# A change to a kernel

A Trainium2 kernel in Tile. Each change is traced through the code before it is run; then its result is given, and at the end why.

## The inputs

The reference program's inputs, by name, type and shape:

~~~text
x: float32 [32, 512, 256]
adj: float32 [512, 512]
L0_gnn_W1: float32 [512, 256]
L0_gnn_b1: float32 [256]
L0_gnn_W2: float32 [256, 1]
L0_gnn_b2: float32 [1]
L0_gnn_Wa: float32 [256, 256]
L0_gnn_ba: float32 [256]
L0_gnn_Wm: float32 [256, 256]
L0_gnn_bm: float32 [256]
L0_gnn_beta1: float32 []
L0_gnn_beta2: float32 []
L0_gnn_beta3: float32 []
L1_gnn_W: float32 [256, 256]
L1_gnn_b: float32 [256]
L2_gnn_W1: float32 [256, 256]
L2_gnn_W2: float32 [256]
L2_gnn_b2: float32 [1]
L2_gnn_bias2: float32 [256]
L3_gnn_W1: float32 [512, 256]
L3_gnn_b1: float32 [256]
L3_gnn_W2: float32 [256, 1]
L3_gnn_b2: float32 [1]
L3_gnn_Wa: float32 [256, 256]
L3_gnn_ba: float32 [256]
L3_gnn_Wm: float32 [256, 256]
L3_gnn_bm: float32 [256]
L3_gnn_beta1: float32 []
L3_gnn_beta2: float32 []
L3_gnn_beta3: float32 []
~~~

## The kernel

This version passes the check below. Parts that the changes do not touch are left out, as marked.

~~~python
from contextlib import ExitStack
import concourse.bass as bass
import concourse.tile as tile
from concourse import mybir
from concourse.masks import make_identity
from concourse._compat import with_exitstack
F32 = mybir.dt.float32
BF16 = mybir.dt.bfloat16
I32 = mybir.dt.int32
AF = mybir.ActivationFunctionType
ALU = mybir.AluOpType
AX = mybir.AxisListType
PSUM = bass.MemoryType.PSUM
P = 128
N = 512
D = 256
NC = N // P
DC = D // P
G = 32
NB = 4
HALF = NC // 2 * P
K = 2
PANELS = 9
LINES = PANELS * P
CELLS = HALF * N
ITEMS = 2 * PANELS * K
GROUP = NB * D
def mm(nc, out, pairs):
    for n, (lhsT, rhs) in enumerate(pairs):
        nc.tensor.matmul(out, lhsT, rhs, start=(n == 0), stop=(n == len(pairs) - 1))
class Model:
    def __init__(self, ctx, tc, a):
        nc = self.nc = tc.nc
        self.tc, self.a = tc, a
        const = self.const = ctx.enter_context(tc.tile_pool(name="const", bufs=1))
        self.ident = const.tile([P, P], F32, name="ident")
        make_identity(nc, self.ident)
        self.off = const.tile([P, P], F32, name="off")
        nc.vector.tensor_scalar(self.off, self.ident, -1.0, 1.0, ALU.mult, ALU.add)
        self.ones_row = const.tile([1, P], F32, name="ones_row")
        nc.vector.memset(self.ones_row, 1.0)
        self.adj = const.tile([P, NC, N], F32, name="adj")
        for c in range(NC):
            nc.sync.dma_start(self.adj[:, c, :], a["adj"][c * P : (c + 1) * P, :])
        with tc.tile_pool(name="temp", bufs=1) as self.temp:
            self.g0 = self.gnn_weights("L0_gnn")
            self.g3 = self.gnn_weights("L3_gnn")
        self.others()
    def bcast(self, name, n, pool=None):
        t = (pool or self.const).tile([P, n], F32, name=f"bc_{name}")
        self.nc.gpsimd.dma_start(t, self.a[name].partition_broadcast(P))
        return t
    def load(self, name, shape, view, pool=None):
        t = (pool or self.const).tile(shape, F32, name=f"w_{name}")
        self.nc.scalar.dma_start(t, view)
        return t
    def column(self, name):
        t = self.const.tile([P, DC, 1], F32, name=f"col_{name}")
        self.nc.gpsimd.dma_start(t, self.a[name].rearrange("(c p o) -> p c o", p=P, o=1))
        return t
    def gnn_weights(self, L):
        nc, a, const = self.nc, self.a, self.const
        w = {"L": L}
        w["W1"] = self.load(f"{L}_W1", [P, 2 * DC, D], a[f"{L}_W1"].rearrange("(c p) k -> p c k", p=P))
        w["b1bc"] = self.bcast(f"{L}_b1", D)
        w["W2bc"] = const.tile([P, D], F32, name=f"{L}_W2bc")
        nc.gpsimd.dma_start(w["W2bc"], a[f"{L}_W2"].rearrange("k o -> (k o)").partition_broadcast(P))
        w["b2"] = self.bcast(f"{L}_b2", 1)
        w["nb2"] = const.tile([P, 1], F32, name=f"{L}_nb2")
        nc.vector.tensor_scalar(w["nb2"], w["b2"], -1.0, None, ALU.mult)
        beta = {n: self.bcast(f"{L}_beta{n}", 1) for n in (1, 2, 3)}
        w["beta1"] = beta[1]
        w["bcol"] = const.tile([P, DC, 1], F32, name=f"{L}_bcol")
        w["bbc"] = const.tile([P, D], F32, name=f"{L}_bbc")
        for key, n, bias in (("Wa", 2, "ba"), ("Wm", 3, "bm")):
            t = self.load(f"{L}_{key}", [P, DC, D], a[f"{L}_{key}"].rearrange("(c p) e -> p c e", p=P))
            nc.vector.tensor_scalar(t, t, beta[n], None, ALU.mult)
            w[key] = t
            col, bc = self.column(f"{L}_{bias}"), self.bcast(f"{L}_{bias}", D, self.temp)
            if n == 2:
                nc.vector.tensor_scalar(w["bcol"], col, beta[n], None, ALU.mult)
                nc.vector.tensor_scalar(w["bbc"], bc, beta[n], None, ALU.mult)
            else:
                nc.vector.scalar_tensor_tensor(w["bcol"], col, beta[n], w["bcol"], ALU.mult, ALU.add)
                nc.vector.scalar_tensor_tensor(w["bbc"], bc, beta[n], w["bbc"], ALU.mult, ALU.add)
        return w
    def others(self):
# ... lines 88 to 92 left out
        self.twob2 = const.tile([P, 1], F32, name="twob2")
        nc.vector.tensor_scalar(self.twob2, b2, 2.0, None, ALU.mult)
        self.WT_1 = const.tile([P, DC, D], F32, name="WT_1")
        self.WT_2 = const.tile([P, DC, D + 1], F32, name="WT_2")
        self.q_bc = const.tile([P, DC, P], F32, name="q_bc")
        self.adjT_dram = self.tc.dram_tile([P, NC, N], F32, name="adjT_dram")
        with self.tc.tile_pool(name="prep", bufs=2, space=PSUM) as prep, self.tc.tile_pool(name="raw", bufs=1) as raw:
            adjT = raw.tile([P, NC, N], F32, name="adjT")
            W1_1 = self.load("L1_gnn_W", [P, DC, D], a["L1_gnn_W"].rearrange("(c p) d -> p c d", p=P), raw)
            W1_2 = self.load("L2_gnn_W1", [P, DC, D], a["L2_gnn_W1"].rearrange("(c p) i -> p c i", p=P), raw)
            for c in range(NC):
                pt = prep.tile([P, N], F32, name="pt")
# ... lines 105 to 108 left out
            for src, dst in ((W1_1, self.WT_1), (W1_2, self.WT_2)):
                for c in range(DC):
                    pt = prep.tile([P, N], F32, name="pt")
# ... lines 112 to 114 left out
            for c in range(DC):
                pq = prep.tile([P, 1], F32, name="pq")
# ... lines 117 to 119 left out
class Counts:
    def __init__(self, ctx, m):
        nc, tc, const = m.nc, m.tc, m.const
        self.lines = const.tile([P, NC], F32, name="lines")
        self.diag = const.tile([P, NC], F32, name="diag")
        self.excess = const.tile([1, 1], I32, name="excess")
        with tc.tile_pool(name="c_sb", bufs=2) as sb, tc.tile_pool(name="c_ps", bufs=1, space=PSUM) as ps:
            ones_col = sb.tile([P, 1], F32, name="ones_col")
            nc.vector.memset(ones_col, 1.0)
            count = sb.tile([P, NC], F32, name="count")
            for c in range(NC):
                cs = slice(c * P, (c + 1) * P)
                mask = sb.tile([P, N], F32, name="mask")
                junk = sb.tile([P, P], F32, name="djunk")
# ... lines 134 to 141 left out
            pc = ps.tile([1, NC], F32, name="pc")
            nc.tensor.matmul(pc, ones_col, self.lines, start=True, stop=True)
            half = sb.tile([1, 2], F32, name="half")
            nc.vector.tensor_reduce(half, pc.rearrange("p (h c) -> p h c", h=2), AX.X, ALU.add)
            most = sb.tile([1, 1], F32, name="most")
            nc.vector.tensor_reduce(most, half, AX.X, ALU.max)
            nc.vector.tensor_scalar(self.excess, most, float(-LINES), None, ALU.add)
class Edges:
    def __init__(self, ctx, m, counts, cells):
        nc, tc = m.nc, m.tc
        const = ctx.enter_context(tc.tile_pool(name="edges", bufs=1))
        self.iu = const.tile([P, 2 * PANELS], I32, name="iu")
        self.iv, self.cell = (const.tile([P, ITEMS], I32, name=n) for n in ("iv", "cell"))
        self.value = const.tile([P, ITEMS], F32, name="value")
        self.own = const.tile([P, NC], I32, name="own")
# ... lines 157 to 159 left out
        with ExitStack() as sub:
            one = sub.enter_context(tc.tile_pool(name="e_one", bufs=1))
            tmp = sub.enter_context(tc.tile_pool(name="e_tmp", bufs=4))
            ps = sub.enter_context(tc.tile_pool(name="e_ps", bufs=2, space=PSUM))
            def sheet(name, n=ITEMS, dtype=F32):
                return one.tile([P, n], dtype, name=name)
# ... lines 166 to 172 left out
            upto = one.tile([P, NC, N], BF16, name="upto")
# ... lines 174 to 179 left out
            adjT = one.tile([P, NC, N], F32, name="adjT")
            nc.sync.dma_start(adjT, m.adjT_dram)
            maskT = one.tile([P, NC, N], BF16, name="maskT")
            rows = one.tile([P, NC, 2, N], F32, name="rows")
            first, base, end = sheet("first", NC), sheet("base", NC), sheet("end", NC)
            pb = ps.tile([P, NC], F32, name="pb")
# ... lines 186 to 197 left out
            full = one.tile([P, NC, LINES], BF16, name="full")
            for c in range(NC):
                pr = ps.tile([P, N], F32, name="pr")
# ... lines 201 to 204 left out
            pu = ps.tile([P, 2 * PANELS], F32, name="pu")
# ... lines 206 to 208 left out
            u, node = sheet("u", 2 * PANELS), sheet("node", 2 * PANELS)
            nc.vector.tensor_scalar(u, pu, float(HALF - 1), None, ALU.min)
            nc.vector.tensor_copy(node, u)
            nc.vector.tensor_scalar(node[:, 1::2], u[:, 1::2], float(HALF), None, ALU.add)
            inode = sheet("inode", 2 * PANELS, I32)
            nc.vector.tensor_copy(inode, node)
            nc.vector.tensor_scalar(self.iu, node, 2.0, None, ALU.mult)
            there, v, t = sheet("there"), sheet("v"), sheet("t")
            nc.vector.tensor_scalar(t, slot, 1.0, None, ALU.add)
            for k in range(ITEMS):
                at = slice(k, k + 1)
                if k % K == 0:
                    got = tmp.tile([P, 2 * N], F32, name="got")
                    index = bass.IndirectOffsetOnAxis(ap=inode[:, k // K : k // K + 1], axis=0)
                    nc.gpsimd.indirect_dma_start(out=got, out_offset=None, in_=lists, in_offset=index)
                rank, adj = got[:, 0:N], got[:, N:]
                junk = tmp.tile([P, N], F32, name="junk", bufs=2)
                nc.vector.scalar_tensor_tensor(
                    junk, rank, t[:, at], adj, ALU.is_equal, ALU.mult, accum_out=self.value[:, at]
                )
                nc.vector.scalar_tensor_tensor(junk, rank, slot[:, at], ones, ALU.is_le, ALU.mult, accum_out=v[:, at])
            nc.vector.tensor_scalar(there, v, float(N), None, ALU.is_lt)
            nc.vector.tensor_scalar(v, v, float(N - 1), None, ALU.min)
            nc.vector.tensor_scalar(self.iv, v, 2.0, 1.0, ALU.mult, ALU.add)
            by_panel = "p (a k) -> p a k"
            nc.vector.tensor_scalar(u, u, float(N), None, ALU.mult)
            nc.vector.tensor_tensor(
                t.rearrange(by_panel, k=K),
                v.rearrange(by_panel, k=K),
                u.unsqueeze(2).to_broadcast([P, 2 * PANELS, K]),
                ALU.add,
            )
            nc.vector.tensor_scalar(slot, slot, float(CELLS), None, ALU.add)
            nc.vector.tensor_tensor(t, t, slot, ALU.subtract)
            nc.vector.tensor_tensor(t, t, there, ALU.mult)
            nc.vector.tensor_tensor(self.cell, t, slot, ALU.add)
            zero = one.tile([P, CELLS * NB // P], F32, name="zero")
            nc.gpsimd.memset(zero, 0.0)
            for c in cells:
                nc.scalar.dma_start(c[0:CELLS, :].rearrange("(p a) b -> p (a b)", p=P), zero)
class Group:
    def __init__(self, sp, w, name):
        self.w = w
        self.table = sp.dram.tile([2 * N, GROUP], F32, name=f"table_{name}")
        self.cells = sp.cells[name[0]]
        self.s = sp.grp.tile([P, ITEMS, NB], F32, name=f"s{name[0]}")
        self.self_s = sp.grp.tile([P, NC, NB], F32, name=f"self_s{name[0]}")
def by_two(t, n=2):
    return t.rearrange("p (c d) -> p c d", c=n)
class Sparse:
    def __init__(self, ctx, m, counts, xr, outr, B):
        self.m, self.nc, self.tc, self.counts = m, m.nc, m.tc, counts
        tc = m.tc
        self.xr, self.outr = xr, outr
        pool = lambda n, b, **k: ctx.enter_context(tc.tile_pool(name=n, bufs=b, **k))
        self.dram = pool("dram", 1, space=bass.MemoryType.DRAM)
        self.cells = {
            k: [self.dram.tile([CELLS + LINES * K, NB], F32, name=f"cells_{k}{q}") for q in range(2)] for k in "03"
        }
        self.e = Edges(ctx, m, counts, self.cells["0"] + self.cells["3"])
        self.adjT = pool("adjT1", 1).tile([P, NC, N], F32, name="adjT")
        m.nc.sync.dma_start(self.adjT, m.adjT_dram)
        self.grp = pool("grp", 3)
        self.act, self.small, self.gath = pool("act", 1), pool("small", 2), pool("gath", 6)
        self.ps = pool("ps", 8, space=PSUM)
        self.x2s = self.dram.tile([B, P, NC, D], F32, name="x2s")
    def psum(self):
        return self.ps.tile([P, N], F32, name="pst", tag="pst")
    def weave(self, streams):
        order = []
        for k, (_, n, a, b) in enumerate(streams):
            order += [(a + (b - a) * (j + 0.5) / n, k, j) for j in range(n)]
        for _, k, _ in sorted(order):
            next(streams[k][0], None)
        for g, _, _, _ in streams:
            for _ in g:
                raise AssertionError("more pieces than told")
    def turned(self, h, name, tag=None):
        nc = self.nc
        hT = self.act.tile([P, DC, N], F32, name=name, tag=tag or name)
        for c in range(DC):
            pt = self.psum()
            for r in range(NC):
                nc.tensor.transpose(pt[:, r * P : (r + 1) * P], h[:, r, c * P : (c + 1) * P], self.m.ident)
            nc.scalar.copy(hT[:, c, :], pt)
        return hT
    def pre(self, g, b, hT):
        nc, w = self.nc, g.w
        rows = g.table.rearrange("(c p k) (b d) -> p c k b d", p=P, k=2, b=NB)
        for c in range(NC):
            cs = slice(c * P, (c + 1) * P)
            pp = self.psum()
            mm(nc, pp, [(hT[:, d, cs], w["W1"][:, d::DC, :]) for d in range(DC)])
            puv = self.small.tile([P, 2, D], F32, name="puv")
            nc.vector.tensor_tensor(puv[:, 0, :], pp[:, 0:D], w["b1bc"], ALU.add)
            nc.scalar.copy(puv[:, 1, :], pp[:, D:])
            nc.sync.dma_start(rows[:, c, :, b, :], puv)
            both = self.small.tile([P, D], F32, name="both", bufs=1)
            nc.gpsimd.tensor_tensor(both, puv[:, 0, :], puv[:, 1, :], ALU.add)
            nc.vector.scalar_tensor_tensor(
                both, both, 0.0, w["W2bc"], ALU.max, ALU.mult, accum_out=g.self_s[:, c, b : b + 1]
            )
            yield
    def sigmoid(self, w, t):
        nc = self.nc
        nc.scalar.activation(t, t, AF.Exp, bias=w["nb2"], scale=-1.0)
        nc.vector.tensor_scalar(t, t, 1.0, None, ALU.add)
        nc.vector.reciprocal(t, t)
    def put(self, g, half, at, s):
        self.nc.gpsimd.indirect_dma_start(
            out=g.cells[half], out_offset=bass.IndirectOffsetOnAxis(ap=at, axis=0), in_=s, in_offset=None
        )
    def fetch(self, rows, g, at):
        self.nc.gpsimd.indirect_dma_start(
            out=rows, out_offset=None, in_=g.table, in_offset=bass.IndirectOffsetOnAxis(ap=at, axis=0)
        )
    def edges(self, g):
        nc, e, w = self.nc, self.e, g.w
        flat = "p c b -> p (c b)"
        self.sigmoid(w, g.self_s.rearrange(flat))
        diag = self.counts.diag.unsqueeze(2).to_broadcast([P, NC, NB])
        nc.vector.tensor_tensor(g.self_s, g.self_s, diag, ALU.mult)
        ready = [(c // 2, e.own[:, c : c + 1], g.self_s[:, c, :]) for c in (0, 2, 1, 3)]
        done = 0
        for k in range(ITEMS):
            if k % K == 0:
                mine = self.gath.tile([P, GROUP], F32, name="mine", bufs=2)
                self.fetch(mine, g, e.iu[:, k // K : k // K + 1])
            rows = self.gath.tile([P, GROUP], F32, name="rows")
            self.fetch(rows, g, e.iv[:, k : k + 1])
            if ready and k > 2:
                self.put(g, *ready.pop(0))
            nc.vector.tensor_tensor(rows, rows, mine, ALU.add)
            for b in range(NB):
                part = rows[:, b * D : (b + 1) * D]
                at = g.s[:, k, b : b + 1]
                nc.vector.scalar_tensor_tensor(part, part, 0.0, w["W2bc"], ALU.max, ALU.mult, accum_out=at)
            if k % 4 == 3 or k == ITEMS - 1:
                ks = slice(done, k + 1)
                self.sigmoid(w, g.s[:, ks, :].rearrange(flat))
                value = e.value[:, ks].unsqueeze(2).to_broadcast([P, k + 1 - done, NB])
                nc.vector.tensor_tensor(g.s[:, ks, :], g.s[:, ks, :], value, ALU.mult)
                ready += [(j // K % 2, e.cell[:, j : j + 1], g.s[:, j, :]) for j in range(done, k + 1)]
                done = k + 1
            yield
        for r in ready:
            self.put(g, *r)
        yield
    def load(self, g, layer):
        tiles = []
        for c in range(NC):
            t = self.act.tile([P, N, NB], F32, name=f"SA{layer}", bufs=NC)
            cells = g.cells[c // 2][c % 2 * P * N : (c % 2 + 1) * P * N, :]
            self.nc.sync.dma_start(t.rearrange("p v b -> p (v b)"), cells.rearrange("(p v) b -> p (v b)", p=P))
            tiles.append(t)
        return tiles
    def gnn(self, g, h, hT, layer):
        nc, m, w = self.nc, self.m, g.w
        hWa = self.act.tile([P, NC, D], F32, name=f"hWa{layer}")
        for c in range(0, NC, 2):
            pp = self.psum()
            for k in range(2):
                cs = slice((c + k) * P, (c + k + 1) * P)
                mm(nc, pp[:, k * D : (k + 1) * D], [(hT[:, d, cs], w["Wa"][:, d, :]) for d in range(DC)])
            nc.scalar.copy(hWa[:, c : c + 2, :], by_two(pp))
            yield
        mhT = self.act.tile([P, DC, N], F32, name=f"mhT{layer}")
        for c in range(DC):
            pm = self.psum()
            mm(nc, pm, [(h[:, r, c * P : (c + 1) * P], m.adj[:, r, :]) for r in range(NC)])
            nc.vector.tensor_tensor(mhT[:, c, :], pm, hT[:, c, :], ALU.mult)
            yield
        self.out = hWa, mhT
    def first(self, g, i):
        for b in range(NB):
            h = self.act.tile([P, NC, D], F32, name="h0", tag="h")
            self.nc.sync.dma_start(h, self.xr[i + b])
            hT = self.turned(h, "hT0", "hT")
            yield
            yield from self.pre(g, b, hT)
    def middle(self, g0, g3, i):
        SA = self.load(g0, 0)
        for b in range(NB):
            yield from self.middle_one(g0, g3, b, i + b, SA)
    def middle_one(self, g0, g3, b, i, SA):
        nc, m, w = self.nc, self.m, g0.w
        act, small, psum = self.act, self.small, self.psum
        h = act.tile([P, NC, D], F32, name="h1")
        nc.sync.dma_start(h, self.xr[i])
        hT = self.turned(h, "hT1")
        yield
        yield from self.gnn(g0, h, hT, 0)
        hWa, mhT = self.out
        flat = act.tile([P, NC, N], F32, name="flat", tag="eT")
        for r in range(NC):
            nc.scalar.copy(flat[:, r, :], SA[r][:, :, b])
        zT = hT
        for c in range(DC):
            cs = slice(c * P, (c + 1) * P)
            pz = psum()
            pairs = [(w["Wm"][:, d, cs], mhT[:, d, :]) for d in range(DC)]
            mm(nc, pz, pairs + [(hWa[:, r, cs], flat[:, r, :]) for r in range(NC)])
            nc.scalar.activation(zT[:, c, :], hT[:, c, :], AF.Identity, bias=w["bcol"][:, c, :], scale=w["beta1"])
            nc.vector.tensor_tensor(zT[:, c, :], zT[:, c, :], pz, ALU.add)
            yield
        zW = act.tile([P, NC, D], F32, name="zW", tag="hWa0")
        for c in range(0, NC, 2):
            pw = psum()
            for k in range(2):
                cs = slice((c + k) * P, (c + k + 1) * P)
                mm(nc, pw[:, k * D : (k + 1) * D], [(zT[:, d, cs], m.WT_1[:, d, :]) for d in range(DC)])
            nc.scalar.copy(zW[:, c : c + 2, :], by_two(pw))
            yield
        yT = act.tile([P, DC, N], F32, name="yT")
        for c in range(DC):
            py = psum()
            mm(nc, py, [(zW[:, r, c * P : (c + 1) * P], self.adjT[:, r, :]) for r in range(NC)])
            nc.scalar.activation(yT[:, c, :], py, AF.Relu, bias=m.b_1[:, c, :])
            nc.vector.tensor_tensor(yT[:, c, :], yT[:, c, :], zT[:, c, :], ALU.add)
            yield
        f1 = small.tile([P, N], F32, name="f1", bufs=1)
        pf = psum()
        mm(nc, pf, [(m.q_bc[:, c, :], yT[:, c, :]) for c in range(DC)])
        nc.scalar.copy(f1, pf)
        feats = act.tile([P, NC, D], F32, name="feats", tag="mhT0")
        eT = act.tile([P, NC, N], F32, name="eT")
        yield
        for ic in range(NC):
            pn = psum()
            mm(nc, pn[:, 0 : D + 1], [(yT[:, r, ic * P : (ic + 1) * P], m.WT_2[:, r, :]) for r in range(DC)])
            nc.scalar.copy(feats[:, ic, :], pn[:, 0:D])
            fcol = small.tile([P, 1], F32, name="fcol", bufs=4)
            nc.vector.tensor_scalar(fcol, pn[:, D : D + 1], m.twob2, None, ALU.add)
            t = small.tile([P, N], F32, name="logit")
            nc.scalar.activation(t, f1, AF.Identity, bias=fcol)
            nc.vector.scalar_tensor_tensor(t, t, 0.01, t, ALU.mult, ALU.max)
            mx = small.tile([P, 1], F32, name="mx", bufs=4)
            nc.vector.tensor_tensor_reduce(t, t, m.adj[:, ic, :], 1.0, -3.0e38, ALU.add, ALU.max, mx)
            nmx = small.tile([P, 1], F32, name="nmx", bufs=4)
            nc.vector.tensor_scalar(nmx, mx, -1.0, None, ALU.mult)
            total = small.tile([P, 1], F32, name="total", bufs=4)
            ex = small.tile([P, N], F32, name="ex", bufs=3)
            nc.scalar.activation(ex, t, AF.Exp, bias=nmx, accum_out=total)
            rs = small.tile([P, 1], F32, name="rs", bufs=4)
            nc.vector.reciprocal(rs, total)
            nc.vector.tensor_scalar(ex, ex, rs, None, ALU.mult)
            yield
            if ic:
                self.put_back(eT, ic - 1, last)
                yield
            last = ex
        self.put_back(eT, NC - 1, last)
        yield
        xT = yT
        for c in range(DC):
            cs = slice(c * P, (c + 1) * P)
            pv = psum()
            mm(nc, pv, [(feats[:, jc, cs], eT[:, jc, :]) for jc in range(NC)])
            nc.vector.scalar_tensor_tensor(xT[:, c, :], pv, m.bias2[:, c, :], yT[:, c, :], ALU.add, ALU.add)
            yield
        yield from self.pre(g3, b, xT)
        x2 = act.tile([P, NC, D], F32, name="x2", tag="hT1")
        for c in range(0, NC, 2):
            pt = psum()
            for k in range(2):
                for d in range(DC):
                    at = k * D + d * P
                    nc.tensor.transpose(pt[:, at : at + P], xT[:, d, (c + k) * P : (c + k + 1) * P], m.ident)
            nc.scalar.copy(x2[:, c : c + 2, :], by_two(pt))
            yield
        nc.sync.dma_start(self.x2s[i], x2)
    def put_back(self, eT, ic, ex):
        nc = self.nc
        pt = self.psum()
        for jc in range(NC):
            js = slice(jc * P, (jc + 1) * P)
            nc.tensor.transpose(pt[:, js], ex[:, js], self.m.ident)
        nc.scalar.copy(eT[:, :, ic * P : (ic + 1) * P], by_two(pt, NC))
    def last(self, g, i):
        nc, w = self.nc, g.w
        SA = self.load(g, 3)
        for b in range(NB):
            h = self.act.tile([P, NC, D], F32, name="h3", tag="h")
            nc.sync.dma_start(h, self.x2s[i + b])
            hT = self.turned(h, "hT3", "hT")
            yield
            yield from self.gnn(g, h, hT, 3)
            hWa, mhT = self.out
            o = h
            for c in range(NC):
                nc.vector.scalar_tensor_tensor(o[:, c, :], h[:, c, :], w["beta1"], w["bbc"], ALU.mult, ALU.add)
            for c in range(0, NC, 2):
                pz = self.psum()
                for k in range(2):
                    cs = slice((c + k) * P, (c + k + 1) * P)
                    pairs = [(mhT[:, d, cs], w["Wm"][:, d, :]) for d in range(DC)]
                    mm(nc, pz[:, k * D : (k + 1) * D], pairs + [(SA[r][:, cs, b], hWa[:, r, :]) for r in range(NC)])
                nc.vector.tensor_tensor(o[:, c : c + 2, :], by_two(pz), o[:, c : c + 2, :], ALU.add)
                yield
            nc.sync.dma_start(self.outr[i + b], o)
FIRST, MIDDLE, LAST, EDGES = NB * 5, NB * 29, NB * 7, ITEMS + 1
@with_exitstack
def sparse_path(ctx, m, counts, xr, outr, B):
    sp = Sparse(ctx, m, counts, xr, outr, B)
    streams = []
    for t in range(B // NB):
        g0, g3 = Group(sp, m.g0, f"0_{t}"), Group(sp, m.g3, f"3_{t}")
        streams += [
            (sp.first(g0, t * NB), FIRST, t - 0.78 - 0.7 * (t == 1), t - 0.52 - 0.7 * (t == 1)),
            (sp.edges(g0), EDGES, t - 0.5, t - 0.02),
            (sp.middle(g0, g3, t * NB), MIDDLE, t, t + 1.0),
            (sp.edges(g3), EDGES, t + 1.0, t + 1.48),
            (sp.last(g3, t * NB), LAST, t + 1.52, t + 2.2),
        ]
    sp.weave(streams)
@with_exitstack
def dense_path(ctx, m, xr, outr, B):
    nc, tc, a = m.nc, m.tc, m.a
    keep = ctx.enter_context(tc.tile_pool(name="keep", bufs=1))
    act = ctx.enter_context(tc.tile_pool(name="dact", bufs=1))
    hidp = ctx.enter_context(tc.tile_pool(name="hid", bufs=4))
    small = ctx.enter_context(tc.tile_pool(name="dsmall", bufs=2))
    ps_s = ctx.enter_context(tc.tile_pool(name="ps_s", bufs=2, space=PSUM))
    ps = ctx.enter_context(tc.tile_pool(name="dps", bufs=5, space=PSUM))
    def psum(n=N):
        t = ps.tile([P, N], F32, name="dpst", tag="dpst")
        return t[:, 0:n]
    adjT = keep.tile([P, NC, N], F32, name="adjT")
    nc.sync.dma_start(adjT, m.adjT_dram)
    weights = []
    for w in (m.g0, m.g3):
        w = dict(w)
        L = w["L"]
        slide = keep.tile([P, DC, 2 * G - 1], F32, name=f"{L}_slide")
        nc.vector.memset(slide, 0.0)
        w2 = keep.tile([P, DC, 1], F32, name=f"{L}_w2")
        nc.gpsimd.dma_start(w2, a[f"{L}_W2"].rearrange("(c p) o -> p c o", p=P))
        nc.vector.tensor_copy(slide[:, :, G - 1 : G], w2)
        w["slide"] = slide
        b1 = keep.tile([P, DC, 1], F32, name=f"{L}_b1c")
        nc.gpsimd.dma_start(b1, a[f"{L}_b1"].rearrange("(c p o) -> p c o", p=P, o=1))
        w["b1"] = b1
        weights.append(w)
    g0, g3 = weights
    b_1 = keep.tile([1, D], F32, name="row_b_1")
    nc.gpsimd.dma_start(b_1, a["L1_gnn_b"].partition_broadcast(1))
    bias2 = keep.tile([P, D], F32, name="bc_bias2")
    nc.gpsimd.dma_start(bias2, a["L2_gnn_bias2"].partition_broadcast(P))
    def transposed(src, name):
        t = act.tile([P, DC, N], F32, name=name, tag="srcT", bufs=2)
        for c in range(DC):
            pt = psum()
            for r in range(NC):
                nc.tensor.transpose(pt[:, r * P : (r + 1) * P], src[:, r, c * P : (c + 1) * P], m.ident)
            nc.vector.tensor_copy(t[:, c, :], pt)
        return t
    def gnn(h, w, dest):
        hT = transposed(h, "dhT")
        puT = act.tile([P, DC, N], F32, name="puT")
        pvT = act.tile([P, DC, N], F32, name="pvT")
        for kc in range(DC):
            ks = slice(kc * P, (kc + 1) * P)
            pu = psum()
            mm(nc, pu, [(w["W1"][:, c, ks], hT[:, c, :]) for c in range(DC)])
            nc.scalar.activation(puT[:, kc, :], pu, AF.Identity, bias=w["b1"][:, kc, :])
            pv = psum()
            mm(nc, pv, [(w["W1"][:, DC + c, ks], hT[:, c, :]) for c in range(DC)])
            nc.vector.tensor_copy(pvT[:, kc, :], pv)
        mT = act.tile([P, DC, N], F32, name="mT")
        for c in range(DC):
            pm = psum()
            mm(nc, pm, [(h[:, r, c * P : (c + 1) * P], m.adj[:, r, :]) for r in range(NC)])
            nc.vector.tensor_tensor(mT[:, c, :], pm, hT[:, c, :], ALU.mult)
        SA = act.tile([P, NC, N], F32, name="dSA")
        turn = 0
        for uc in range(NC):
            s = ps_s.tile([P, N], F32, name="ds")
            for t in range(G):
                for kc in range(DC):
                    hid = hidp.tile([P, P // G, N], F32, name="hid")
                    for j in range(P // G):
                        u = uc * P + j * G + t
                        scalar = puT[:, kc, u : u + 1]
                        if turn % 3 == 2:
                            nc.scalar.activation(hid[:, j, :], pvT[:, kc, :], AF.Relu, bias=scalar)
                        else:
                            nc.vector.tensor_scalar(hid[:, j, :], pvT[:, kc, :], scalar, 0.0, ALU.add, ALU.max)
                        turn += 1
                    for j in range(P // G):
                        nc.tensor.matmul(
                            s[j * G : (j + 1) * G, :],
                            w["slide"][:, kc, G - 1 - t : 2 * G - 1 - t],
                            hid[:, j, :],
                            start=(t == 0 and kc == 0),
                            stop=(t == G - 1 and kc == DC - 1),
                        )
            nc.scalar.activation(SA[:, uc, :], s, AF.Sigmoid, bias=w["b2"])
            nc.vector.tensor_tensor(SA[:, uc, :], SA[:, uc, :], m.adj[:, uc, :], ALU.mult)
        aT = act.tile([P, DC, N], F32, name="aT")
        for c in range(DC):
            pa = psum()
            mm(nc, pa, [(h[:, r, c * P : (c + 1) * P], SA[:, r, :]) for r in range(NC)])
            nc.vector.tensor_copy(aT[:, c, :], pa)
        for vc in range(NC):
            vs = slice(vc * P, (vc + 1) * P)
            pz = psum(D)
            mm(
                nc,
                pz,
                [(aT[:, c, vs], w["Wa"][:, c, :]) for c in range(DC)]
                + [(mT[:, c, vs], w["Wm"][:, c, :]) for c in range(DC)]
                + [(m.ones_row, w["bbc"][0:1, :])],
            )
            nc.vector.scalar_tensor_tensor(dest(vc), h[:, vc, :], w["beta1"], pz, ALU.mult, ALU.add)
    def layer1(z):
        msgT = act.tile([P, DC, N], F32, name="msgT")
# ... lines 625 to 628 left out
        y = act.tile([P, NC, D], F32, name="y")
        for ic in range(NC):
# ... lines 631 to 638 left out
    def layer2(y):
        yT = transposed(y, "dyT")
        f1 = act.tile([P, N], F32, name="df1")
# ... lines 642 to 644 left out
        feats = act.tile([P, NC, D + 1], F32, name="dfeats")
        fcol = act.tile([P, NC, 1], F32, name="dfcol")
        yb = act.tile([P, NC, D], F32, name="dyb")
# ... lines 648 to 654 left out
        o = act.tile([P, NC, D], F32, name="dx2")
        for ic in range(NC):
            t = small.tile([P, N], F32, name="dlogit")
            nc.vector.tensor_scalar(t, f1, fcol[:, ic, :], None, ALU.add)
            l = small.tile([P, N], F32, name="dleaky")
            nc.vector.scalar_tensor_tensor(l, t, 0.01, t, ALU.mult, ALU.max)
            nc.vector.tensor_tensor(l, l, m.adj[:, ic, :], ALU.add)
            mx = small.tile([P, 1], F32, name="dmx")
            nc.vector.tensor_reduce(mx, l, AX.X, ALU.max)
            nmx = small.tile([P, 1], F32, name="dnmx")
            nc.vector.tensor_scalar(nmx, mx, -1.0, None, ALU.mult)
            ex = small.tile([P, N], F32, name="dex")
# ... lines 667 to 671 left out
            eT = small.tile([P, N], F32, name="deT")
# ... lines 673 to 675 left out
            rs = small.tile([P, 1], F32, name="drs")
# ... lines 677 to 679 left out
    with tc.For_i(0, B, 1) as i:
        h = act.tile([P, NC, D], F32, name="dh")
        nc.sync.dma_start(h, xr[bass.ds(i, 1)].rearrange("b p c d -> p (b c) d"))
        z = act.tile([P, NC, D], F32, name="dz")
        gnn(h, g0, lambda vc: z[:, vc, :])
        x2 = layer2(layer1(z))
        o = act.tile([P, NC, D], F32, name="do")
# ... lines 687 to 689 left out
def adj_seq_kernel(ctx: ExitStack, tc: tile.TileContext, a: dict, out: bass.AP):
    nc = tc.nc
    x = a["x"]
    B = x.shape[0]
    xr = x.rearrange("b (c p) d -> b p c d", p=P)
    outr = out.rearrange("b (c p) d -> b p c d", p=P)
    m = Model(ctx, tc, a)
    counts = Counts(ctx, m)
# ... lines 698 to 702 left out
_GNN = ["W1", "b1", "W2", "b2", "Wa", "ba", "Wm", "bm", "beta1", "beta2", "beta3"]
_INS = (
# ... lines 705 to 709 left out
_OUT = ((32, 512, 256), "float32")
def kernel(**inputs):
# ... lines 712 to 718 left out
    for name in _INS:
        v = _np.ascontiguousarray(_np.atleast_1d(inputs[name]))
        arrays[f"in_{name}_dram"] = v
        args[name] = nc.dram_tensor(f"in_{name}_dram", v.shape, _mybir.dt.from_np(v.dtype), kind="ExternalInput").ap()
    shape, dtype = _OUT
    out = nc.dram_tensor("out_0_dram", shape, _mybir.dt.from_np(_np.dtype(dtype)), kind="ExternalOutput").ap()
# ... lines 725 to 729 left out
~~~

## The check

Each version is built for the chip and then run in the instruction-level simulator with its race detector on. The run must end, and the outputs must be finite and agree with the reference within bounds. A version can fail by a data race, a semaphore race, a deadlock, NaN or inf, wrong values, a read of memory that it has not written, or a refusal by the build. The simulator fills memory that was never written with NaN and refuses most reads of bytes that still belong to an earlier tile. Tile gives a tile its slot at its first write; tiles of one tag take their slots in the order in which the code first writes them, while other ready work may be reordered; a deadlock over slots is found when the kernel is built.

## Change 1, to the kernel above

~~~diff
--- before.py
+++ after.py
@@ -20,6 +20,7 @@
 NB = 4
 HALF = NC // 2 * P
 K = 2
+LEAD = 2
 PANELS = 9
 LINES = PANELS * P
 CELLS = HALF * N
@@ -269,8 +270,9 @@
         self.adjT = pool("adjT1", 1).tile([P, NC, N], F32, name="adjT")
         m.nc.sync.dma_start(self.adjT, m.adjT_dram)
         self.grp = pool("grp", 3)
-        self.act, self.small, self.gath = pool("act", 1), pool("small", 2), pool("gath", 6)
+        self.act, self.small, self.gath = pool("act", 1), pool("small", 2), pool("gath", 5)
         self.ps = pool("ps", 8, space=PSUM)
+        self.later = []
         self.x2s = self.dram.tile([B, P, NC, D], F32, name="x2s")
     def psum(self):
         return self.ps.tile([P, N], F32, name="pst", tag="pst")
@@ -295,25 +297,39 @@
     def pre(self, g, b, hT):
         nc, w = self.nc, g.w
         rows = g.table.rearrange("(c p k) (b d) -> p c k b d", p=P, k=2, b=NB)
+        behind = None
+        def finish(c, puv):
+            nc.sync.dma_start(rows[:, c, :, b, :], puv)
+            both = self.small.tile([P, D], F32, name="both", bufs=1)
+            nc.gpsimd.tensor_tensor(both, puv[:, 0, :], puv[:, 1, :], ALU.add)
+            return both, g.self_s[:, c, b : b + 1]
+        def dot(both, to):
+            nc.vector.scalar_tensor_tensor(both, both, 0.0, w["W2bc"], ALU.max, ALU.mult, accum_out=to)
         for c in range(NC):
             cs = slice(c * P, (c + 1) * P)
             pp = self.psum()
             mm(nc, pp, [(hT[:, d, cs], w["W1"][:, d::DC, :]) for d in range(DC)])
-            puv = self.small.tile([P, 2, D], F32, name="puv")
+            puv = self.small.tile([P, 2, D], F32, name="puv", bufs=3)
             nc.vector.tensor_tensor(puv[:, 0, :], pp[:, 0:D], w["b1bc"], ALU.add)
             nc.scalar.copy(puv[:, 1, :], pp[:, D:])
-            nc.sync.dma_start(rows[:, c, :, b, :], puv)
-            both = self.small.tile([P, D], F32, name="both", bufs=1)
-            nc.gpsimd.tensor_tensor(both, puv[:, 0, :], puv[:, 1, :], ALU.add)
-            nc.vector.scalar_tensor_tensor(
-                both, both, 0.0, w["W2bc"], ALU.max, ALU.mult, accum_out=g.self_s[:, c, b : b + 1]
-            )
-            yield
-    def sigmoid(self, w, t):
-        nc = self.nc
-        nc.scalar.activation(t, t, AF.Exp, bias=w["nb2"], scale=-1.0)
-        nc.vector.tensor_scalar(t, t, 1.0, None, ALU.add)
-        nc.vector.reciprocal(t, t)
+            for f in self.later:
+                f()
+            self.later = []
+            if behind:
+                both = finish(*behind)
+                self.later.append(lambda both=both: dot(*both))
+            behind = c, puv
+            yield
+        self.later.append(lambda: dot(*finish(*behind)))
+    def settle(self):
+        for f in self.later:
+            f()
+        self.later = []
+    def exp_of(self, w, t):
+        self.nc.scalar.activation(t, t, AF.Exp, bias=w["nb2"], scale=-1.0)
+    def sigmoid_of(self, t):
+        self.nc.vector.tensor_scalar(t, t, 1.0, None, ALU.add)
+        self.nc.vector.reciprocal(t, t)
     def put(self, g, half, at, s):
         self.nc.gpsimd.indirect_dma_start(
             out=g.cells[half], out_offset=bass.IndirectOffsetOnAxis(ap=at, axis=0), in_=s, in_offset=None
@@ -325,32 +341,52 @@
     def edges(self, g):
         nc, e, w = self.nc, self.e, g.w
         flat = "p c b -> p (c b)"
-        self.sigmoid(w, g.self_s.rearrange(flat))
-        diag = self.counts.diag.unsqueeze(2).to_broadcast([P, NC, NB])
-        nc.vector.tensor_tensor(g.self_s, g.self_s, diag, ALU.mult)
-        ready = [(c // 2, e.own[:, c : c + 1], g.self_s[:, c, :]) for c in (0, 2, 1, 3)]
+        own = g.self_s.rearrange(flat)
+        ready, runs, fetched = [], [], {}
+        mine = None
+        def own_1():
+            self.sigmoid_of(own)
+            diag = self.counts.diag.unsqueeze(2).to_broadcast([P, NC, NB])
+            nc.vector.tensor_tensor(g.self_s, g.self_s, diag, ALU.mult)
+            ready.extend((c // 2, e.own[:, c : c + 1], g.self_s[:, c, :]) for c in (0, 2, 1, 3))
+        def run_1(ks):
+            self.sigmoid_of(g.s[:, ks, :].rearrange(flat))
+            value = e.value[:, ks].unsqueeze(2).to_broadcast([P, ks.stop - ks.start, NB])
+            nc.vector.tensor_tensor(g.s[:, ks, :], g.s[:, ks, :], value, ALU.mult)
+            ready.extend((j // K % 2, e.cell[:, j : j + 1], g.s[:, j, :]) for j in range(ks.start, ks.stop))
+        todo = [(2, lambda: self.exp_of(w, own)), (4, own_1)]
         done = 0
-        for k in range(ITEMS):
-            if k % K == 0:
-                mine = self.gath.tile([P, GROUP], F32, name="mine", bufs=2)
-                self.fetch(mine, g, e.iu[:, k // K : k // K + 1])
-            rows = self.gath.tile([P, GROUP], F32, name="rows")
-            self.fetch(rows, g, e.iv[:, k : k + 1])
-            if ready and k > 2:
-                self.put(g, *ready.pop(0))
-            nc.vector.tensor_tensor(rows, rows, mine, ALU.add)
+        for k in range(-LEAD, ITEMS):
+            n = k + LEAD
+            if n < ITEMS:
+                if n % K == 0:
+                    mine = self.gath.tile([P, GROUP], F32, name="mine", bufs=2)
+                    self.fetch(mine, g, e.iu[:, n // K : n // K + 1])
+                rows = self.gath.tile([P, GROUP], F32, name="rows")
+                self.fetch(rows, g, e.iv[:, n : n + 1])
+                fetched[n] = rows, mine
+            if k < 0:
+                continue
+            for _ in range(2 if len(ready) > 4 else 1):
+                if ready:
+                    self.put(g, *ready.pop(0))
+            rows, other = fetched.pop(k)
+            nc.vector.tensor_tensor(rows, rows, other, ALU.add)
             for b in range(NB):
                 part = rows[:, b * D : (b + 1) * D]
                 at = g.s[:, k, b : b + 1]
                 nc.vector.scalar_tensor_tensor(part, part, 0.0, w["W2bc"], ALU.max, ALU.mult, accum_out=at)
-            if k % 4 == 3 or k == ITEMS - 1:
+            if k % 4 == 3 or k >= ITEMS - 3:
                 ks = slice(done, k + 1)
-                self.sigmoid(w, g.s[:, ks, :].rearrange(flat))
-                value = e.value[:, ks].unsqueeze(2).to_broadcast([P, k + 1 - done, NB])
-                nc.vector.tensor_tensor(g.s[:, ks, :], g.s[:, ks, :], value, ALU.mult)
-                ready += [(j // K % 2, e.cell[:, j : j + 1], g.s[:, j, :]) for j in range(done, k + 1)]
+                near = k >= ITEMS - 4
+                todo.append((k + (1 if near else 2), lambda ks=ks: self.exp_of(w, g.s[:, ks, :].rearrange(flat))))
+                todo.append((k + (1 if near else 3), lambda ks=ks: run_1(ks)))
                 done = k + 1
-            yield
+            while todo and todo[0][0] <= k:
+                todo.pop(0)[1]()
+            yield
+        for _, f in todo:
+            f()
         for r in ready:
             self.put(g, *r)
         yield
@@ -362,8 +398,8 @@
             self.nc.sync.dma_start(t.rearrange("p v b -> p (v b)"), cells.rearrange("(p v) b -> p (v b)", p=P))
             tiles.append(t)
         return tiles
-    def gnn(self, g, h, hT, layer):
-        nc, m, w = self.nc, self.m, g.w
+    def hWa(self, g, hT, layer):
+        nc, w = self.nc, g.w
         hWa = self.act.tile([P, NC, D], F32, name=f"hWa{layer}")
         for c in range(0, NC, 2):
             pp = self.psum()
@@ -371,34 +407,51 @@
                 cs = slice((c + k) * P, (c + k + 1) * P)
                 mm(nc, pp[:, k * D : (k + 1) * D], [(hT[:, d, cs], w["Wa"][:, d, :]) for d in range(DC)])
             nc.scalar.copy(hWa[:, c : c + 2, :], by_two(pp))
-            yield
+            yield hWa
+    def mhT(self, h, hT, layer):
+        nc = self.nc
         mhT = self.act.tile([P, DC, N], F32, name=f"mhT{layer}")
         for c in range(DC):
             pm = self.psum()
-            mm(nc, pm, [(h[:, r, c * P : (c + 1) * P], m.adj[:, r, :]) for r in range(NC)])
+            mm(nc, pm, [(h[:, r, c * P : (c + 1) * P], self.m.adj[:, r, :]) for r in range(NC)])
             nc.vector.tensor_tensor(mhT[:, c, :], pm, hT[:, c, :], ALU.mult)
-            yield
-        self.out = hWa, mhT
+            yield mhT
     def first(self, g, i):
+        def load(b):
+            h = self.act.tile([P, NC, D], F32, name="h0", tag="h", bufs=2)
+            self.nc.sync.dma_start(h, self.xr[i + b])
+            return h
+        h = load(0)
         for b in range(NB):
-            h = self.act.tile([P, NC, D], F32, name="h0", tag="h")
-            self.nc.sync.dma_start(h, self.xr[i + b])
+            ahead = load(b + 1) if b < NB - 1 else None
             hT = self.turned(h, "hT0", "hT")
             yield
             yield from self.pre(g, b, hT)
+            h = ahead
+        self.settle()
     def middle(self, g0, g3, i):
         SA = self.load(g0, 0)
+        h = self.fresh(i)
+        hT = self.turned(h, "hT1")
+        yield
+        ahead = self.hWa(g0, hT, 0)
+        for hWa in ahead:
+            yield
         for b in range(NB):
-            yield from self.middle_one(g0, g3, b, i + b, SA)
-    def middle_one(self, g0, g3, b, i, SA):
+            keep = [h, hT, hWa]
+            yield from self.middle_one(g0, g3, b, i + b, SA, keep)
+            h, hT, hWa = keep
+        self.settle()
+    def fresh(self, i):
+        h = self.act.tile([P, NC, D], F32, name="h1")
+        self.nc.sync.dma_start(h, self.xr[i])
+        return h
+    def middle_one(self, g0, g3, b, i, SA, keep):
         nc, m, w = self.nc, self.m, g0.w
         act, small, psum = self.act, self.small, self.psum
-        h = act.tile([P, NC, D], F32, name="h1")
-        nc.sync.dma_start(h, self.xr[i])
-        hT = self.turned(h, "hT1")
-        yield
-        yield from self.gnn(g0, h, hT, 0)
-        hWa, mhT = self.out
+        h, hT, hWa = keep
+        for mhT in self.mhT(h, hT, 0):
+            yield
         flat = act.tile([P, NC, N], F32, name="flat", tag="eT")
         for r in range(NC):
             nc.scalar.copy(flat[:, r, :], SA[r][:, :, b])
@@ -411,6 +464,8 @@
             nc.scalar.activation(zT[:, c, :], hT[:, c, :], AF.Identity, bias=w["bcol"][:, c, :], scale=w["beta1"])
             nc.vector.tensor_tensor(zT[:, c, :], zT[:, c, :], pz, ALU.add)
             yield
+        if b < NB - 1:
+            keep[0] = self.fresh(i + 1)
         zW = act.tile([P, NC, D], F32, name="zW", tag="hWa0")
         for c in range(0, NC, 2):
             pw = psum()
@@ -433,32 +488,38 @@
         feats = act.tile([P, NC, D], F32, name="feats", tag="mhT0")
         eT = act.tile([P, NC, N], F32, name="eT")
         yield
+        exs, ahead = [], None
         for ic in range(NC):
             pn = psum()
             mm(nc, pn[:, 0 : D + 1], [(yT[:, r, ic * P : (ic + 1) * P], m.WT_2[:, r, :]) for r in range(DC)])
             nc.scalar.copy(feats[:, ic, :], pn[:, 0:D])
             fcol = small.tile([P, 1], F32, name="fcol", bufs=4)
             nc.vector.tensor_scalar(fcol, pn[:, D : D + 1], m.twob2, None, ALU.add)
-            t = small.tile([P, N], F32, name="logit")
-            nc.scalar.activation(t, f1, AF.Identity, bias=fcol)
-            nc.vector.scalar_tensor_tensor(t, t, 0.01, t, ALU.mult, ALU.max)
-            mx = small.tile([P, 1], F32, name="mx", bufs=4)
-            nc.vector.tensor_tensor_reduce(t, t, m.adj[:, ic, :], 1.0, -3.0e38, ALU.add, ALU.max, mx)
-            nmx = small.tile([P, 1], F32, name="nmx", bufs=4)
-            nc.vector.tensor_scalar(nmx, mx, -1.0, None, ALU.mult)
+            ex = small.tile([P, N], F32, name="ex", bufs=4)
+            nc.scalar.activation(ex, f1, AF.Identity, bias=fcol)
+            nc.vector.scalar_tensor_tensor(ex, ex, 0.01, ex, ALU.mult, ALU.max)
+            mn = small.tile([P, 1], F32, name="mn", bufs=4)
+            nc.vector.tensor_tensor_reduce(ex, ex, m.adj[:, ic, :], -1.0, 3.0e38, ALU.add, ALU.min, mn)
             total = small.tile([P, 1], F32, name="total", bufs=4)
-            ex = small.tile([P, N], F32, name="ex", bufs=3)
-            nc.scalar.activation(ex, t, AF.Exp, bias=nmx, accum_out=total)
+            nc.scalar.activation(ex, ex, AF.Exp, bias=mn, scale=-1.0, accum_out=total)
             rs = small.tile([P, 1], F32, name="rs", bufs=4)
             nc.vector.reciprocal(rs, total)
             nc.vector.tensor_scalar(ex, ex, rs, None, ALU.mult)
-            yield
-            if ic:
-                self.put_back(eT, ic - 1, last)
+            exs.append(ex)
+            yield
+            if ic == 1 and b < NB - 1:
+                keep[1] = self.turned(keep[0], "hT1")
+                ahead = self.hWa(g0, keep[1], 0)
                 yield
-            last = ex
-        self.put_back(eT, NC - 1, last)
-        yield
+            if ic > 1:
+                self.put_back(eT, ic - 2, exs[ic - 2])
+                yield
+        if ahead:
+            keep[2] = next(ahead)
+            yield
+        for ic in (NC - 2, NC - 1):
+            self.put_back(eT, ic, exs[ic])
+            yield
         xT = yT
         for c in range(DC):
             cs = slice(c * P, (c + 1) * P)
@@ -466,8 +527,11 @@
             mm(nc, pv, [(feats[:, jc, cs], eT[:, jc, :]) for jc in range(NC)])
             nc.vector.scalar_tensor_tensor(xT[:, c, :], pv, m.bias2[:, c, :], yT[:, c, :], ALU.add, ALU.add)
             yield
+        if ahead:
+            next(ahead)
+            yield
         yield from self.pre(g3, b, xT)
-        x2 = act.tile([P, NC, D], F32, name="x2", tag="hT1")
+        x2 = act.tile([P, NC, D], F32, name="x2", tag="eT")
         for c in range(0, NC, 2):
             pt = psum()
             for k in range(2):
@@ -486,14 +550,28 @@
         nc.scalar.copy(eT[:, :, ic * P : (ic + 1) * P], by_two(pt, NC))
     def last(self, g, i):
         nc, w = self.nc, g.w
+        def load(b):
+            h = self.act.tile([P, NC, D], F32, name="h3", tag="h", bufs=2)
+            nc.sync.dma_start(h, self.x2s[i + b])
+            return h
+        h = load(0)
         SA = self.load(g, 3)
+        ahead = load(1)
+        hT = self.turned(h, "hT3", "hT")
+        yield
+        done = None
         for b in range(NB):
-            h = self.act.tile([P, NC, D], F32, name="h3", tag="h")
-            nc.sync.dma_start(h, self.x2s[i + b])
-            hT = self.turned(h, "hT3", "hT")
-            yield
-            yield from self.gnn(g, h, hT, 3)
-            hWa, mhT = self.out
+            for hWa in self.hWa(g, hT, 3):
+                yield
+            if done is not None:
+                nc.sync.dma_start(self.outr[i + b - 1], done)
+                if b < NB - 1:
+                    ahead = load(b + 1)
+            for mhT in self.mhT(h, hT, 3):
+                yield
+            if b < NB - 1:
+                hT = self.turned(ahead, "hT3", "hT")
+                yield
             o = h
             for c in range(NC):
                 nc.vector.scalar_tensor_tensor(o[:, c, :], h[:, c, :], w["beta1"], w["bbc"], ALU.mult, ALU.add)
@@ -505,8 +583,9 @@
                     mm(nc, pz[:, k * D : (k + 1) * D], pairs + [(SA[r][:, cs, b], hWa[:, r, :]) for r in range(NC)])
                 nc.vector.tensor_tensor(o[:, c : c + 2, :], by_two(pz), o[:, c : c + 2, :], ALU.add)
                 yield
-            nc.sync.dma_start(self.outr[i + b], o)
-FIRST, MIDDLE, LAST, EDGES = NB * 5, NB * 29, NB * 7, ITEMS + 1
+            done, h = o, ahead
+        nc.sync.dma_start(self.outr[i + NB - 1], done)
+FIRST, MIDDLE, LAST, EDGES = NB * 5, NB * 28 + 3, NB * 7, ITEMS + 1
 @with_exitstack
 def sparse_path(ctx, m, counts, xr, outr, B):
     sp = Sparse(ctx, m, counts, xr, outr, B)
~~~

### Trace

1. Hunks in order.
- `LEAD = 2`.
- Tag `rows` of pool `gath` goes from 6 to 5 slots; the shared list `self.later` is added.
- `pre`: `puv` gets `bufs=3`; the table DMA, `both` and the dot into `self_s` are deferred; `settle`, `exp_of` and `sigmoid_of` are added.
- `edges`: fetches run two items ahead on tags `rows` and `mine`; sigmoids go through `todo`.
- `gnn` splits into `hWa` and `mhT`.
- `first`: tag `h` gets two slots and is prefetched.
- `middle`: `h1`, `hT1` and `hWa0` are made ahead through `keep`.
- Softmax is in place in `ex` (`bufs=4`) with a min reduce; `logit` is removed.
- `x2` moves to tag `eT`.
- `last`: prefetch on tag `h`, delayed output DMA.
- `MIDDLE = NB * 28 + 3`.

2. Yield counts. The old `middle_one`: 1 + 4 (gnn) + 2 + 2 + 2 + 1 + (4 + 3 + 1) + 2 + 4 + 2 = 28, while the constant says 29 per sample. `weave` raises only when pieces remain, so overstating by one is harmless, and 29 × 4 = 116 covered 112.
The new one for b < 3: mhT 2, pz 2, zW 2, yT 2, f1 1, softmax 4 + 1 + 2, ahead 1, put_back 2, pv 2, ahead 1, pre 4, x2 2 = 28. For b = 3 it is 25. Total 3 + 84 + 25 = 112 ≤ 115, so the tail with `settle` runs at call 113.
`last`: 1 + 3 × 7 + 6 = 28 = `LAST`; the tail DMA runs in the final loop of `weave`, without a yield. `edges`: 36 + 1 = 37 = `EDGES`.

3. `first` has exactly 20 yields and `FIRST` = 20. Its `self.settle()` lies after the 20th yield, so it runs only in the final loop of `weave`. When `pre(g, 3, hT)` is at its 20th yield (c = 3), the state is: `finish` for c = 2 has been written, its `dot` sits in `self.later`, and `behind = (3, puv)`. The line `self.later.append(lambda: dot(*finish(*behind)))` comes after the last `yield`, so it too is traced only on a 21st `next`. That call comes in `for g, _, _, _ in streams: for _ in g`, after every stream has been woven.

4. What depends on that tail? `finish(3, puv)` for b = 3 writes `rows[:, 3, :, 3, :]` of `g0.table`: nodes 384 to 511, columns 768 to 1023. The dot writes `g.self_s[:, 3, 3:4]`. In trace order both come after all of `edges(g0)`, which runs over t − 0.5 to t − 0.02.
- `self.fetch(mine, g, e.iu[...])`: at n = 0 the panel is in the lower half. At n = 2 `node[:, 1::2]` adds `HALF`, giving nodes 256 to 511, and `iv` may name any node up to 511. Rows of nodes ≥ 384 carry 1024 columns, the last 256 of them unwritten, since `table_0_t` is a fresh DRAM tile per group.
- At k = 2, `exp_of(w, own)` reads all of `self_s`, including column (3, 3), which nothing has written under this tile.

5. The deferred dot for c = 2 at t = 0. `first` spans −0.78 to −0.52 and `edges` −0.5 to −0.02. The next `pre` call that flushes `self.later` belongs to `first` of t = 1 (1 − 0.78 − 0.7 = −0.48 onward). Its piece 0 at −0.4735 is `turned`, and its piece 1 at −0.4605 is `pre` with the flush. The `edges` pieces sit at −0.5 + 0.48(j + 0.5)/37: −0.4935, −0.4805, −0.4676 for k = 2. So `exp_of(own)` at −0.4676 precedes the flush and reads `self_s[:, 2, 3]` unwritten as well.

6. Does the stranded `puv` deadlock the build first? The `puv` of (t = 0, b = 3, c = 3) is released only after `finish`, which is traced at the end of the kernel. The same holds for each of the 8 groups' `first`. The tag has `bufs=3`.
- After `first` of t = 0, one slot is held.
- After `first` of t = 1, two are held.
- With one free slot, `pre` writes `puv` c = 0, then needs `puv` c = 1 before `finish(0)` in trace order. The scheduler may reorder: `finish(0)` is an SP DMA plus a gpsimd add that depend only on `puv` 0 and a `both` slot, so they can be placed ahead.
- The stranded `finish` is in the same position. Its DMA writes `table`, so it has a write-after-read edge on the gathers of `edges(g0)`, which can complete. Its gpsimd add is the first write of a `both` tile.

7. Tiles of tag `both` (`bufs=1`) are first written in code order. The stranded `both` tiles are written last in code, after every `both` of later groups. So `both` of stranded t = 0 waits for all ordinary `both` tiles through t = 7. Those need their `puv` tiles. The stranded `puv` is freed only after the stranded add reads it. After `first` of t = 2 completes, three stranded `puv` hold all three slots. The next `pre` is in `middle` of t = 1 (its first `pre` falls near 1.22 to 1.25, and `first` of t = 2 spans 1.22 to 1.48), and any `pre` after 1.48 needs a fourth slot. The cycle: the new `puv` waits for a slot; the slot waits for the stranded add; that add waits for later `both` tiles; those wait for the new `puv`. With B = 32 there are 8 groups, so the cycle is reached. The lines calling `sparse_path` are left out of `adj_seq_kernel`, and B comes from `x.shape[0]`.

8. `middle` has three spare calls, so its tail and `settle` run near t + 0.98, before `edges(g3)` at t + 1.0. No stranding there. `last` strands its final `o` on tag `h`, freed by `dma_start(self.outr[i + NB - 1], done)`. The passing code also traced that DMA late; it reads only `o` and needs no new tile, so the scheduler can move it ahead and the slot returns.

9. `edges` slots. At k = 0, `mine` 0 and `mine` 1 (n = 2) are live. At k = 2, n = 4 asks for a third while only `mine` 1 is still needed, and `mine` 0 was last read at k = 1. Two slots suffice. `rows` has 3 live of 5. `todo` pops from the head only: exp at k + 2 precedes `run_1` at k + 3, and the leftovers run in list order.

10. Tags in `middle_one`. The new `hT1` at ic = 1 follows the last read of `zT` in the yT add. The new `hWa0` follows the last read of `zW`. `h1` is reloaded after `mhT` has read it. `x2` on `eT` follows the `pv` matmuls. On tag `h`, `last` holds two tiles while `first` of t + 3 (t + 2.22 on) starts after it ends; `first` of t + 2 ends at t + 1.48, before `last` begins.

11. Softmax: `mn` = min of −(x + adj) = −max. The reduce writes `ex` scaled by −1, and `Exp` with `scale=-1.0` and `bias=mn` gives exp(x + adj − max). This is consistent if the scale applies to the written output; the Trainium skill does not say.

12. Space: one `rows` slot is freed (4 KiB) and `logit` is removed (4 KiB). Added are `h` +4 KiB, `puv` +2 KiB and `ex` +2 KiB, for a net of zero.

13. Weighing. Two faults stem from the untraced tail of `first`. The unwritten reads of `table` and `self_s` (steps 4 and 5) would appear in simulation. The slot cycle on `puv` and `both` (step 7) holds on every schedule and is found at build, so it is met first. The forecast is a deadlock, with the unwritten read as the runner-up.

Verdict before the run: it deadlocks (chance of passing: 3 in 100).

### Result

The version deadlocked.

~~~text
DeadlockException: Deadlock detected!
Tile puv_9617 (needed by I-9618, InstTensorTensor from kernel.py::313) is waiting for a slot of tag 'puv' (without tag= or offset=, a tile's tag is its name) of pool 'small' (bufs=3); all of that tag's slots are held by puv_5969, puv_6504, puv_9586.
Tile h1_11094 (needed by I-11095, InstDMACopy from kernel.py::447) is waiting for a slot of tag 'h1' (without tag= or offset=, a tile's tag is its name) of pool 'act' (bufs=1); all of that tag's slots are held by h1_10925.
Tile h0_11508 (needed by I-11509, InstDMACopy from kernel.py::422) is waiting for a slot of tag 'h' of pool 'act' (bufs=2); all of that tag's slots are held by h3_10353, h3_10808.
Tile pst_10788 (needed by I-10789, InstMatmult from kernel.py::31) is waiting for a slot of tag 'pst' (without tag= or offset=, a tile's tag is its name) of pool 'ps' (bufs=8); all of that tag's slots are held by pst_10196, pst_10223, pst_10232, pst_10262, pst_10764, pst_9614, pst_9624, pst_9634.
If the tiles on a line above must be live at the same time, raise bufs= for their tag or give some of them another tag.
  line 804, in kernel: with _tile.TileContext(nc) as tc:
~~~

## Trying a fix

Step 7 found it, on step 3's count. puv_9617, a table piece's add at line 313, waits because puv_5969, puv_6504 and very likely puv_9586 are stranded last pieces of `first`, filling bufs=3. The waits for h1_11094, h0_11508 and pst_10788 look like followers.

~~~diff
--- before.py
+++ after.py
@@ -586,5 +586,5 @@
             done, h = o, ahead
         nc.sync.dma_start(self.outr[i + NB - 1], done)
-FIRST, MIDDLE, LAST, EDGES = NB * 5, NB * 28 + 3, NB * 7, ITEMS + 1
+FIRST, MIDDLE, LAST, EDGES = NB * 5 + 1, NB * 28 + 3, NB * 7 + 1, ITEMS + 1
 @with_exitstack
 def sparse_path(ctx, m, counts, xr, outr, B):
~~~

Call 21 of `first` now queues the last `finish` and settles it before `edges` begins, so table and `self_s` are whole. At most two streams run `pre` together, so three `puv` slots suffice, and each flush precedes the next `both`. `last` likewise sends its final output in call 29. No space is added. The remaining risk is a fault behind this one, such as the min-reduce softmax or slots of tag `h`. Chance of passing: 88 in 100.

The patched version passed the check.

The run confirms that the two longer counts together remove the deadlock, and that the scaled min reduce and the slots of tag `h` pass too; the patched version was not run on a chip. The patch cures the fault for the check and gives up no prefetch or deferral of the change. Neither count was run alone, so the need of `NB * 7 + 1` is not proven; the cycle of step 7 passes only through the tail of `first`. A `yield` after `self.settle()` would change nothing with 21 pieces told; with 20 told, the closing loop of `weave` would raise its `AssertionError`.

## Why change 1 failed

The deciding rule is Tile's: tiles of one tag are first written in the order in which the code writes them. Other ready work may be moved ahead, but a late first write of `both` cannot pass the `both` tiles written before it in the code. Before the change `pre` and `first` had no code after their last yield, so 20 calls traced all of `first`, and `weave`'s closing loop found nothing to add there. Call 21 restores that, before `edges` at t − 0.5, so the columns of `table` and `self_s` in steps 4 and 5 are written before they are read.

On a chip. The build stops while the instructions are being ordered, so no program exists and nothing reaches a chip.

The trace in hindsight. Steps 3 and 7 decided it: 20 yields against `FIRST` = 20, then the cycle between `puv` and `both`. The patched version passes with `NB * 28 + 3` = 115 pieces, which shows that `middle` yields no more than that, in agreement with the 112 of step 2. The doubt of step 11 on the scaled reduce output is settled for the simulator, since the patched version keeps those lines. The unwritten reads of steps 4 and 5 were never run, because the build stopped first. Step 4 rested on left-out lines of `Edges` for the indices, and step 7 on the left-out call of `sparse_path`.

To carry over. When a change moves work past a generator's last `yield` in a woven kernel, count the yields against the piece constant and find where the tail is traced. If the tail both frees a tile and first writes a tile of a shared tag, count the stranded tiles against `bufs`.
